# Output and FFN biases folded into the residuals on GpSimd, q/k bias matmuls moved after the cross-attention loop, and the attention copies rebalanced between ScalarE and VectorE

A Trainium2 kernel in raw Bass, reviewed for correctness before it was run.

## The reference

~~~python
import numpy as np
import jax
import jax.numpy as jnp
def _softmax(x, axis=-1):
    return jax.nn.softmax(x, axis=axis)
def _gelu(x):
    return jax.nn.gelu(x, approximate=True)
def _silu(x):
    return jax.nn.silu(x)
def _sigmoid(x):
    return jax.nn.sigmoid(x)
def _layernorm(x, axis=-1, eps=1e-05):
    m = jnp.mean(x, axis=axis, keepdims=True)
    v = jnp.var(x, axis=axis, keepdims=True)
    return (x - m) / jnp.sqrt(v + eps)
def _scatter_add(tgt, idx, src, axis=0):
    return tgt.at[idx].add(src)
def _segment_sum(src, seg, n):
    return jax.ops.segment_sum(src, seg, n)
kernel_name = 'mk_perceiver_d1_seqx_r4_26162e'
def setup_inputs(seed: int=0):
    np.random.seed(seed)
    _w = jnp.asarray
    def _rec_inputs():
        import jax
        import jax.numpy as jnp
        _rk = jax.random.key(seed)
        x = 2.818e-05 + 1 * jax.random.normal(jax.random.fold_in(_rk, 1), (1, 128, 256), jnp.float32)
        _lenS = 128 - jax.random.randint(jax.random.fold_in(_rk, 7), (1,), 0, max(1, 128 // 4) + 1, jnp.int32)
        _lenS2 = 12544 - jax.random.randint(jax.random.fold_in(_rk, 8), (1,), 0, max(1, 12544 // 4) + 1, jnp.int32)
        _ctx_1024P = jax.random.normal(jax.random.fold_in(_rk, 11), (1, 16, 256), jnp.float32)
        _ctx_1024c = jax.random.dirichlet(jax.random.fold_in(_rk, 511), 0.3 * jnp.ones((16,), jnp.float32), (1, 12544))
        _ctx_1024t = jnp.einsum('bsk,bkd->bsd', _ctx_1024c, _ctx_1024P)
        _ctx_1024t = _ctx_1024t * jax.lax.rsqrt(jnp.mean(jnp.square(_ctx_1024t)) + 1e-12) * 0.953939
        ctx_1024 = -0.000392918 + 0.999932 * (_ctx_1024t + 0.3 * jax.random.normal(jax.random.fold_in(_rk, 611), (1, 12544, 256), jnp.float32))
        return (x, ctx_1024)
    x, ctx_1024 = _rec_inputs()
    def _L0_xattn_setup():
        import jax, jax.numpy as jnp
        import numpy as np
        key = jax.random.key(seed)
        k1, k2 = jax.random.split(key)
        B, S_ENC, S_DEC, D = (8, 512, 512, 256)
        enc_outputs = jax.random.normal(k1, (B, S_ENC, D), dtype=jnp.float32)
        dec_outputs = jax.random.normal(k2, (B, S_DEC, D), dtype=jnp.float32)
        return {'enc_outputs': enc_outputs, 'dec_outputs': dec_outputs}
    _L0_xattn_all = _L0_xattn_setup()
    _L0_xattn_in = {k: v for k, v in _L0_xattn_all.items() if k in ()}
    del _L0_xattn_all
    def _L0_attn_setup():
        import jax, jax.numpy as jnp
        import numpy as np
        import math
        N_HEAD = 16
        key = jax.random.key(seed)
        k1, k2, k3, k4, k5 = jax.random.split(key, 5)
        B, T, C = (8, 256, 256)
        scale = 0.02
        return {'x': jax.random.normal(k1, (B, T, C), dtype=jnp.float32), 'w_attn': jax.random.normal(k2, (C, 3 * C), dtype=jnp.float32) * scale, 'b_attn': jax.random.normal(k3, (3 * C,), dtype=jnp.float32) * scale, 'w_proj': jax.random.normal(k4, (C, C), dtype=jnp.float32) * scale, 'b_proj': jax.random.normal(k5, (C,), dtype=jnp.float32) * scale}
    _L0_attn_all = _L0_attn_setup()
    _L0_attn_in = {k: v for k, v in _L0_attn_all.items() if k in ('w_attn', 'b_attn', 'w_proj', 'b_proj')}
    del _L0_attn_all
    def _L0_ffn_setup():
        import jax, jax.numpy as jnp
        import numpy as np
        key = jax.random.key(seed)
        k1, k2, k3, k4, k5 = jax.random.split(key, 5)
        d_in, d_out, r = (256, 256, 32)
        x = jax.random.normal(k1, (8, 2048, d_in), dtype=jnp.float32)
        W = jax.random.normal(k2, (d_out, d_in), dtype=jnp.float32) * (1.0 / np.sqrt(d_in))
        b = jax.random.normal(k3, (d_out,), dtype=jnp.float32) * 0.01
        V_r = jax.random.normal(k4, (d_in, r), dtype=jnp.float32) * (1.0 / np.sqrt(d_in))
        C = jax.random.normal(k5, (d_out, r), dtype=jnp.float32) * (1.0 / np.sqrt(r))
        return {'x': x, 'W': W, 'b': b, 'V_r': V_r, 'C': C}
    _L0_ffn_all = _L0_ffn_setup()
    _L0_ffn_in = {k: v for k, v in _L0_ffn_all.items() if k in ('W', 'b', 'V_r', 'C')}
    del _L0_ffn_all
    return {'x': x, 'ctx_1024': ctx_1024, 'L0_attn_w_attn': _L0_attn_in['w_attn'], 'L0_attn_b_attn': _L0_attn_in['b_attn'], 'L0_attn_w_proj': _L0_attn_in['w_proj'], 'L0_attn_b_proj': _L0_attn_in['b_proj'], 'L0_ffn_W': _L0_ffn_in['W'], 'L0_ffn_b': _L0_ffn_in['b'], 'L0_ffn_V_r': _L0_ffn_in['V_r'], 'L0_ffn_C': _L0_ffn_in['C']}
def reference(x, ctx_1024, L0_attn_w_attn, L0_attn_b_attn, L0_attn_w_proj, L0_attn_b_proj, L0_ffn_W, L0_ffn_b, L0_ffn_V_r, L0_ffn_C):
    import jax
    import jax.numpy as jnp
    def _L0_xattn_ref(enc_outputs, dec_outputs):
        import jax, jax.numpy as jnp
        import numpy as np
        a_t = jnp.einsum('bed,btd->bet', enc_outputs, dec_outputs)
        a_t = jax.nn.softmax(a_t, axis=-1)
        c_t = jnp.einsum('bet,bed->btd', a_t, enc_outputs)
        return c_t
    def _L0_attn_ref(x, w_attn, b_attn, w_proj, b_proj):
        import jax, jax.numpy as jnp
        import numpy as np
        import math
        N_HEAD = 16
        B, T, C = x.shape
        H = N_HEAD
        hd = C // H
        qkv = jnp.einsum('btc,cd->btd', x, w_attn) + b_attn
        q, k, v = jnp.split(qkv, 3, axis=-1)
        def heads(t):
            return t.reshape(B, T, H, hd).transpose(0, 2, 1, 3)
        q, k, v = (heads(q), heads(k), heads(v))
        att = jnp.einsum('bhqd,bhkd->bhqk', q, k) * (1.0 / math.sqrt(hd))
        causal = jnp.tril(jnp.ones((T, T), dtype=bool))
        att = jnp.where(causal, att, jnp.float32(-jnp.inf))
        att = jax.nn.softmax(att, axis=-1)
        y = jnp.einsum('bhqk,bhkd->bhqd', att, v)
        y = y.transpose(0, 2, 1, 3).reshape(B, T, C)
        return jnp.einsum('btc,cd->btd', y, w_proj) + b_proj
    def _L0_ffn_ref(x, W, b, V_r, C):
        import jax, jax.numpy as jnp
        import numpy as np
        base = jnp.einsum('bsd,od->bso', x, W) + b
        correction = jnp.einsum('bsr,or->bso', jnp.einsum('bsd,dr->bsr', x, V_r), C)
        return base + correction
    x = x + _L0_xattn_ref(ctx_1024, _layernorm(x, axis=-1))
    x = x + _L0_attn_ref(_layernorm(x, axis=-1), L0_attn_w_attn, L0_attn_b_attn, L0_attn_w_proj, L0_attn_b_proj)
    x = x + _L0_ffn_ref(_layernorm(x, axis=-1), L0_ffn_W, L0_ffn_b, L0_ffn_V_r, L0_ffn_C)
    return x
_drawn_inputs = setup_inputs
def setup_inputs(seed=0):
    import zlib
    import numpy as np
    out = dict(_drawn_inputs(seed))
    spreads = {}
    factors = {'L0_attn_w_attn': 8.0,
     'L0_attn_b_attn': 8.0,
     'L0_attn_w_proj': 8.0,
     'L0_attn_b_proj': 61.369,
     'L0_ffn_W': 8.0,
     'L0_ffn_b': 64.0,
     'L0_ffn_V_r': 8.0,
     'L0_ffn_C': 8.0}
    for name, (base, spread) in spreads.items():
        noise = np.random.default_rng([zlib.crc32(name.encode()), seed]).standard_normal(out[name].shape)
        drawn = base * np.exp(spread * noise) if base else spread * noise
        out[name] = jnp.asarray(drawn.astype(out[name].dtype))
    for name, factor in factors.items():
        out[name] = (out[name] * factor).astype(out[name].dtype)
    return out
~~~

## The kernel before

This version passed the check below.

~~~python
from contextlib import ExitStack
import concourse.bass as bass
from concourse import mybir
F32 = mybir.dt.float32
F32R = mybir.dt.float32r
BF16 = mybir.dt.bfloat16
ALU = mybir.AluOpType
ACT = mybir.ActivationFunctionType
AX_X = mybir.AxisListType.X
P = 128
NHEAD = 16
EPS = 1e-5
MASKED = -1e30
STEP = 2
UNROLL = 8
CHUNK = 4
RING = STEP * UNROLL
SLOTS = RING // CHUNK
LAG = 3
PEELED = 4
SPLITS = 4
def perceiver_kernel(nc, x, ctx_rows, ctx_cols, w_qk, b_qk, w_v, b_v, w_proj, b_proj,
                     w_ffn, b_ffn, v_r, c_t, out):
    T, D = x.shape
    DC = D // P
    TILES = ctx_rows.shape[1] // D
    STEPS = TILES // STEP
    LOADS = -(-TILES // CHUNK)
    HD = D // NHEAD
    GROUPS = 4
    HM = NHEAD // GROUPS
    R = v_r.shape[-1]
    HA = HD + 1
    SCALE = float(HD) ** -0.5
    assert T == P and TILES % STEP == 0 and RING % CHUNK == 0
    with ExitStack() as ctx:
        def sb(name, shape, dt=F32):
            return ctx.enter_context(nc.sbuf_tensor(name, shape, dt))
        def psum(name, shape):
            return ctx.enter_context(nc.psum_tensor(name, shape, F32))
        def sem(name):
            return ctx.enter_context(nc.semaphore(name))
        x0 = sb("x0", [P, D])
        x1 = sb("x1", [P, D])
        x2 = sb("x2", [P, D])
        x3 = sb("x3", [P, D])
        normed = sb("normed", [P, D])
        normed_t = sb("normed_t", [P, DC, P])
        query_t = sb("query_t", [P, DC, P])
        bn = sb("bn", [P, 6])
        mean_var = sb("mean_var", [P, 2])
        var_eps = sb("var_eps", [P, 1])
        zeros = sb("zeros", [P, P])
        minus_half = sb("minus_half", [P, 1])
        rstd = sb("rstd", [P, 1])
        rows_ring = sb("rows_ring", [P, RING, D])
        cols_ring = sb("cols_ring", [P, RING, DC, P])
        neg_max = sb("neg_max", [P, 2, STEP])
        exps = sb("exps", [P, 2, STEP, P])
        sums = sb("sums", [P, 2, STEP])
        inv_sums = sb("inv_sums", [P, 2, STEP])
        probs = sb("probs", [P, SPLITS, STEP, 2, P], F32R)
        rows_split = sb("rows_split", [P, SPLITS, STEP, 2, D], F32R)
        ident = sb("ident", [P, P])
        ident_bf = sb("ident_bf", [P, P], BF16)
        mask = sb("mask", [P, P], BF16)
        warm = sb("warm", [P, 512], BF16)
        ones = sb("ones", [1, P])
        blocks = sb("blocks", [HM, HM, P])
        wqk_sb = sb("wqk_sb", [P, DC, 2 * HM, P])
        bqk_sb = sb("bqk_sb", [HM, 2, P])
        wv_sb = sb("wv_sb", [P, DC, D])
        bv_sb = sb("bv_sb", [1, D])
        wproj_sb = sb("wproj_sb", [P, DC, D])
        bproj_sb = sb("bproj_sb", [1, D])
        wffn_sb = sb("wffn_sb", [P, DC, D])
        bffn_sb = sb("bffn_sb", [1, D])
        vr_sb = sb("vr_sb", [P, DC, R])
        ct_sb = sb("ct_sb", [R, D])
        q_t = sb("q_t", [P, HM, P])
        k_t = sb("k_t", [P, HM, P])
        v_ones = sb("v_ones", [P, NHEAD, HA])
        head_max = sb("head_max", [P, GROUPS, HM])
        shifted = sb("shifted", [P, GROUPS, HM, P])
        head_exp = sb("head_exp", [P, GROUPS, HM, P])
        head_exp_t = sb("head_exp_t", [P, GROUPS, HM, P])
        head_inv = sb("head_inv", [P, NHEAD])
        y = sb("y", [P, NHEAD, HD])
        y_t = sb("y_t", [P, DC, P])
        low_t = sb("low_t", [R, P])
        bank = [psum(f"bank{i}", [P, 512]) for i in range(8)]
        scores = [bank[0], bank[1]]
        weighted = bank[2]
        turn = bank[5]
        head_scores = [bank[0], bank[1], bank[3], bank[4]]
        q_ps, k_ps, v_ps = bank[7], bank[6], bank[2]
        exp_t_ps = [bank[7], bank[6], bank[5], bank[0]]
        y_ps = bank[2]
        proj_ps, low_ps, ffn_ps = bank[3], bank[0], bank[4]
        x_landed = sem("x_landed")
        bqk_landed = sem("bqk_landed")
        warm_ready = sem("warm_ready")
        rows_landed = [sem(f"rows_landed{i}") for i in range(SLOTS)]
        cols_landed = [sem(f"cols_landed{i}") for i in range(SLOTS)]
        weights_landed = sem("weights_landed")
        consts_ready = sem("consts_ready")
        pool_step = sem("pool_step")
        dve_step = sem("dve_step")
        stats_ready = sem("stats_ready")
        rstd_ready = sem("rstd_ready")
        normed_ready = sem("normed_ready")
        turned = sem("turned")
        turn_copied = sem("turn_copied")
        scores_ready = sem("scores_ready")
        max_ready = sem("max_ready")
        exps_ready = sem("exps_ready")
        probs_high = sem("probs_high")
        probs_ready = sem("probs_ready")
        rows_high = sem("rows_high")
        rows_ready = sem("rows_ready")
        summed = sem("summed")
        x1_ready = sem("x1_ready")
        qkv_ready = sem("qkv_ready")
        q_copied = sem("q_copied")
        k_copied = sem("k_copied")
        v_copied = sem("v_copied")
        head_scores_ready = sem("head_scores_ready")
        head_max_ready = sem("head_max_ready")
        shifted_ready = sem("shifted_ready")
        head_exp_ready = sem("head_exp_ready")
        exp_turned = sem("exp_turned")
        exp_t_copied = [sem(f"exp_t_copied{j}") for j in range(GROUPS)]
        y_summed = sem("y_summed")
        y_ready = sem("y_ready")
        y_turned = sem("y_turned")
        y_t_copied = sem("y_t_copied")
        proj_ready = sem("proj_ready")
        low_ready = sem("low_ready")
        low_copied = sem("low_copied")
        ffn_ready = sem("ffn_ready")
        x3_ready = sem("x3_ready")
        out_stored = sem("out_stored")
        weights = [(wqk_sb, w_qk), (wv_sb, w_v), (bv_sb, b_v),
                   (wproj_sb, w_proj), (bproj_sb, b_proj), (wffn_sb, w_ffn), (bffn_sb, b_ffn),
                   (vr_sb, v_r), (ct_sb, c_t)]
        NCONSTS = 8
        WARM_START, WARM_NORM, WARM_EXPS, WARM_Y = 11, 10, 6, 2
        block = ctx.enter_context(nc.Block())
        LOOPS = (STEPS - PEELED) // UNROLL
        def pipeline(eng, step):
            for s in range(PEELED):
                step(s, s)
            with eng.Fori(0, LOOPS) as i:
                for k in range(UNROLL):
                    step((PEELED + k) % UNROLL, UNROLL * i + (PEELED + k))
            for s in range(PEELED + LOOPS * UNROLL, STEPS + LAG):
                step(s % UNROLL, s)
        @block.sync
        def _(sp):
            sp.dma_start(x0[:], x).then_inc(x_landed, 16)
            sp.dma_start(bqk_sb[:], b_qk).then_inc(bqk_landed, 16)
            def load(slot, first, count, used):
                ring = slice(slot * CHUNK, slot * CHUNK + count)
                if used is not None:
                    sp.wait_ge(scores_ready, used)
                sp.dma_start(cols_ring[:, ring].rearrange("p t c e -> p (t c e)"),
                             ctx_cols[:, bass.ds(first * D, count * D)]).then_inc(cols_landed[slot], 16)
                if used is not None:
                    sp.wait_ge(rows_ready, used)
                sp.dma_start(rows_ring[:, ring].rearrange("p t d -> p (t d)"),
                             ctx_rows[:, bass.ds(first * D, count * D)]).then_inc(rows_landed[slot], 16)
            for n in range(SLOTS):
                load(n, n * CHUNK, CHUNK, None)
            full = TILES // CHUNK // SLOTS
            with sp.Fori(1, full) as i:
                for slot in range(SLOTS):
                    load(slot, i * RING + slot * CHUNK, CHUNK,
                         i * UNROLL + (slot * CHUNK // STEP - UNROLL + CHUNK // STEP))
            for n in range(full * SLOTS, LOADS):
                load(n % SLOTS, n * CHUNK, min(CHUNK, TILES - n * CHUNK), (n - SLOTS + 1) * CHUNK // STEP)
            for dst, src in weights:
                sp.dma_start(dst[:], src).then_inc(weights_landed, 16)
            sp.wait_ge(x3_ready, 1)
            sp.dma_start(out, x3[:]).then_inc(out_stored, 16)
            sp.wait_ge(out_stored, 16)
        @block.gpsimd
        def _(pool):
            pool.memset(ident[:], 0.0).then_inc(pool_step, 1)
            pool.memset(ident_bf[:], 0.0).then_inc(pool_step, 1)
            pool.memset(mask[:], 0.0).then_inc(pool_step, 1)
            pool.memset(blocks[:], 1.0).then_inc(pool_step, 1)
            pool.memset(minus_half[:], -0.5).then_inc(consts_ready, 1)
            pool.memset(ones[:], 1.0).then_inc(consts_ready, 1)
            pool.memset(zeros[:], 0.0).then_inc(consts_ready, 1)
            pool.memset(v_ones[:], 1.0).then_inc(consts_ready, 1)
            pool.wait_ge(pool_step, 4)
            pool.affine_select(out=ident[:], in_=ident[:], compare_op=ALU.not_equal, fill=1.0, base=0,
                               pattern=[[-1, P]], channel_multiplier=1).then_inc(consts_ready, 1)
            pool.affine_select(out=ident_bf[:], in_=ident_bf[:], compare_op=ALU.not_equal, fill=1.0, base=0,
                               pattern=[[-1, P]], channel_multiplier=1).then_inc(consts_ready, 1)
            pool.affine_select(out=mask[:], in_=mask[:], compare_op=ALU.is_ge, fill=MASKED, base=0,
                               pattern=[[-1, P]], channel_multiplier=1).then_inc(consts_ready, 1)
            pool.affine_select(out=blocks[:], in_=blocks[:], compare_op=ALU.is_equal, fill=0.0, base=0,
                               pattern=[[-1, HM], [0, P]], channel_multiplier=1).then_inc(consts_ready, 1)
            pool.wait_ge(consts_ready, NCONSTS)
            def inverse_std(n):
                pool.wait_ge(stats_ready, n + 1)
                pool.tensor_tensor(rstd[:], var_eps[:], minus_half[:], ALU.pow).then_inc(rstd_ready, 1)
            def step(k, s):
                if isinstance(s, int) and s >= STEPS:
                    return
                b = k % SPLITS
                pool.wait_ge(rows_high, s + 1)
                pool.tensor_tensor(rows_split[:, b, :, 1, :], rows_ring[:, k * STEP:(k + 1) * STEP, :],
                                   rows_split[:, b, :, 0, :].bitcast(F32), ALU.subtract).then_inc(rows_ready, 1)
            inverse_std(0)
            pipeline(pool, step)
            inverse_std(1)
            inverse_std(2)
        @block.tensor
        def _(pe):
            def turn_normed(n):
                pe.wait_ge(normed_ready, n + 1)
                for c in range(DC):
                    last = pe.transpose(turn[:, c * P:(c + 1) * P], normed[:, c * P:(c + 1) * P], ident[:])
                last.then_inc(turned, 1)
            def step(k, s):
                static = isinstance(s, int)
                if not static or s < STEPS:
                    if k % (CHUNK // STEP) == 0:
                        slot = k * STEP // CHUNK
                        pe.wait_ge(cols_landed[slot], 16 * (s // UNROLL + 1) if static
                                   else 2 * s + (16 - 2 * k))
                    if not static or s >= 2:
                        pe.wait_ge(exps_ready, s - 1)
                    for t in range(STEP):
                        for c in range(DC):
                            last = pe.matmul(scores[k % 2][:, t * P:(t + 1) * P],
                                             cols_ring[:, k * STEP + t, c, :], query_t[:, c, :],
                                             start=(c == 0), stop=(c == DC - 1))
                    last.then_inc(scores_ready, 1)
                if not static or s >= LAG:
                    b = k - LAG
                    pe.wait_ge(probs_ready, s - LAG + 1)
                    pe.wait_ge(rows_ready, s - LAG + 1)
                    for t in range(STEP):
                        pe.matmul(weighted[:], probs[:, b % SPLITS, t, 0, :],
                                  rows_split[:, b % SPLITS, t].rearrange("p i d -> p (i d)"),
                                  start=False, stop=False, skip_group_check=True)
                        last = pe.matmul(weighted[:, 0:D], probs[:, b % SPLITS, t, 1, :],
                                         rows_split[:, b % SPLITS, t, 0, :], start=False,
                                         stop=(static and s == STEPS + LAG - 1 and t == STEP - 1),
                                         skip_group_check=True)
                    last.then_inc(summed, 1)
            def keep_warm(count):
                for _ in range(count):
                    pe.matmul(turn[:], warm[:, 0:P], warm[:], start=True, stop=True)
            def mask_scores(j):
                pe.matmul(head_scores[j][:], ident_bf[:], mask[:].unsqueeze(1).to_broadcast([P, HM, P]),
                          start=True, stop=False, skip_group_check=True)
            pe.wait_ge(warm_ready, 1)
            keep_warm(WARM_START)
            pe.wait_ge(consts_ready, NCONSTS)
            mask_scores(2)
            mask_scores(3)
            pe.wait_ge(bqk_landed, 16)
            for i, ps in enumerate((q_ps, k_ps)):
                pe.matmul(ps[:], bqk_sb[:, i, :], blocks[:].rearrange("p m t -> p (m t)"),
                          start=True, stop=False, skip_group_check=True)
            turn_normed(0)
            pe.matmul(weighted[:, 0:D], ident[:], x0[:], start=True, stop=False, skip_group_check=True)
            pe.matmul(weighted[:, D:2 * D], zeros[:], x0[:], start=False, stop=False, skip_group_check=True)
            pe.wait_ge(turn_copied, 1)
            pipeline(pe, step)
            pe.wait_ge(exps_ready, STEPS)
            mask_scores(0)
            mask_scores(1)
            pe.wait_ge(weights_landed, 16 * len(weights))
            keep_warm(WARM_NORM)
            pe.wait_ge(x1_ready, 1)
            pe.matmul(v_ps[:, 0:D], ones[:], bv_sb[:], start=True, stop=False, skip_group_check=True)
            turn_normed(1)
            pe.wait_ge(turn_copied, 2)
            for i, ps in enumerate((q_ps, k_ps)):
                for m in range(HM):
                    for c in range(DC):
                        last = pe.matmul(ps[:, m * P:(m + 1) * P], wqk_sb[:, c, i * HM + m, :], normed_t[:, c, :],
                                         start=False, stop=(c == DC - 1), skip_group_check=True)
                last.then_inc(qkv_ready, 1)
            pe.wait_ge(q_copied, 1)
            pe.wait_ge(k_copied, 1)
            for j in range(GROUPS):
                rows = slice(32 * j, 32 * j + HD)
                for m in range(HM):
                    last = pe.matmul(head_scores[j][:, m * P:(m + 1) * P], q_t[rows, m, :], k_t[rows, m, :],
                                     start=False, stop=True, skip_group_check=True)
                last.then_inc(head_scores_ready, 1)
            for c in range(DC):
                last = pe.matmul(v_ps[:, 0:D], normed_t[:, c, :], wv_sb[:, c, :], start=False,
                                 stop=(c == DC - 1), skip_group_check=True)
            last.then_inc(qkv_ready, 1)
            keep_warm(WARM_EXPS)
            def weigh_values(j):
                pe.wait_ge(exp_t_copied[j], 1)
                if j == 0:
                    pe.wait_ge(v_copied, 1)
                for m in range(HM):
                    h = m * GROUPS + j
                    last = pe.matmul(y_ps[:, h * HA:(h + 1) * HA], head_exp_t[:, j, m, :], v_ones[:, h, :],
                                     start=True, stop=True, skip_group_check=True)
                last.then_inc(y_summed, 1)
            for j in range(GROUPS):
                pe.wait_ge(head_exp_ready, j + 1)
                for m in range(HM):
                    last = pe.transpose(exp_t_ps[j][:, m * P:(m + 1) * P], head_exp[:, j, m, :], ident[:])
                last.then_inc(exp_turned, 1)
                if j == GROUPS - 1:
                    pe.matmul(proj_ps[:, 0:D], ones[:], bproj_sb[:], start=True, stop=False, skip_group_check=True)
                    pe.matmul(ffn_ps[:, 0:D], ones[:], bffn_sb[:], start=True, stop=False, skip_group_check=True)
                if j >= 1:
                    weigh_values(j - 1)
            weigh_values(GROUPS - 1)
            keep_warm(WARM_Y)
            pe.wait_ge(y_ready, 1)
            for c in range(DC):
                last = pe.transpose(turn[:, c * P:(c + 1) * P],
                                    y[:].rearrange("p h d -> p (h d)")[:, c * P:(c + 1) * P], ident[:])
            last.then_inc(y_turned, 1)
            pe.wait_ge(y_t_copied, 1)
            for c in range(DC):
                last = pe.matmul(proj_ps[:, 0:D], y_t[:, c, :], wproj_sb[:, c, :], start=False,
                                 stop=(c == DC - 1), skip_group_check=True)
            last.then_inc(proj_ready, 1)
            keep_warm(WARM_NORM)
            turn_normed(2)
            pe.wait_ge(turn_copied, 3)
            for c in range(DC):
                last = pe.matmul(low_ps[0:R, 0:P], vr_sb[:, c, :], normed_t[:, c, :], start=(c == 0),
                                 stop=(c == DC - 1))
            last.then_inc(low_ready, 1)
            for c in range(DC):
                pe.matmul(ffn_ps[:, 0:D], normed_t[:, c, :], wffn_sb[:, c, :], start=False, stop=False,
                          skip_group_check=True)
            pe.wait_ge(low_copied, 1)
            pe.matmul(ffn_ps[:, 0:D], low_t[:], ct_sb[:], start=False, stop=True,
                      skip_group_check=True).then_inc(ffn_ready, 1)
        @block.scalar
        def _(act):
            def exp_step(k, s):
                static = isinstance(s, int)
                if static and s >= STEPS:
                    return
                if k % (CHUNK // STEP) == 0:
                    slot = k * STEP // CHUNK
                    act.wait_ge(rows_landed[slot], 16 * (s // UNROLL + 1) if static else 2 * s + (16 - 2 * k))
                if not static or s >= SPLITS:
                    act.wait_ge(summed, s - (SPLITS - 1))
                act.copy(rows_split[:, k % SPLITS, :, 0, :], rows_ring[:, k * STEP:(k + 1) * STEP, :])\
                   .then_inc(rows_high, 1)
                b = k % 2
                act.wait_ge(max_ready, s + 1)
                if not static or s >= 2:
                    act.wait_ge(probs_ready, s - 1)
                for t in range(STEP):
                    last = act.activation(exps[:, b, t, :], scores[b][:, t * P:(t + 1) * P], ACT.Exp,
                                          bias=neg_max[:, b, t:t + 1], accum_out=sums[:, b, t:t + 1])
                last.then_inc(exps_ready, 1)
            pipeline(act, exp_step)
            act.wait_ge(qkv_ready, 2)
            act.copy(k_t[:].rearrange("p m t -> p (m t)"), k_ps[:]).then_inc(k_copied, 1)
            act.wait_ge(qkv_ready, 3)
            act.copy(v_ones[:, :, 0:HD], v_ps[:, 0:D].rearrange("p (h d) -> p h d", h=NHEAD)).then_inc(v_copied, 1)
            for j in range(GROUPS):
                if j % 2 == 0:
                    act.wait_ge(head_max_ready, j // 2 + 1)
                    for m in range(HM):
                        last = act.activation(head_exp[:, j, m, :], head_scores[j][:, m * P:(m + 1) * P], ACT.Exp,
                                              bias=head_max[:, j, m:m + 1], scale=SCALE)
                    last.then_inc(head_exp_ready, 1)
                else:
                    act.wait_ge(shifted_ready, j // 2 + 1)
                    act.activation(head_exp[:, j], shifted[:, j], ACT.Exp, scale=SCALE).then_inc(head_exp_ready, 1)
            act.wait_ge(exp_turned, GROUPS)
            act.copy(head_exp_t[:, GROUPS - 1].rearrange("p m q -> p (m q)"), exp_t_ps[GROUPS - 1][:])\
               .then_inc(exp_t_copied[GROUPS - 1], 1)
            act.wait_ge(low_ready, 1)
            act.copy(low_t[:], low_ps[0:R, 0:P]).then_inc(low_copied, 1)
        @block.vector
        def _(dve):
            link_count = [0]
            def link(ins):
                link_count[0] += 1
                ins.then_inc(dve_step, 1)
                dve.wait_ge(dve_step, link_count[0])
            def layer_norm(n, src):
                link(dve.bn_stats(bn[:], src[:]))
                link(dve.bn_aggr(mean_var[:], bn[:]))
                dve.tensor_scalar(var_eps[:], mean_var[:, 1:2], EPS, None, ALU.add).then_inc(stats_ready, 1)
                dve.wait_ge(rstd_ready, n + 1)
                dve.tensor_scalar(normed[:], src[:], mean_var[:, 0:1], rstd[:, 0:1], ALU.subtract, ALU.mult)\
                   .then_inc(normed_ready, 1)
            def copy_turn(n, dst):
                dve.wait_ge(turned, n + 1)
                dve.tensor_copy(dst[:].rearrange("p c t -> p (c t)"), turn[:, 0:D]).then_inc(turn_copied, 1)
            dve.memset(warm[:], 0.0).then_inc(warm_ready, 1)
            dve.wait_ge(x_landed, 16)
            layer_norm(0, x0)
            copy_turn(0, query_t)
            links_before = link_count[0]
            def step(k, s):
                static = isinstance(s, int)
                normalizes = (not static or s >= 1) and not (static and s > STEPS)
                if normalizes:
                    b, pb = (k - 1) % 2, (k - 1) % SPLITS
                    dve.wait_ge(exps_ready, s)
                    dve.reciprocal(inv_sums[:, b, :], sums[:, b, :]).then_inc(dve_step, 1)
                if not static or s < STEPS:
                    dve.wait_ge(scores_ready, s + 1)
                    dve.tensor_reduce(neg_max[:, k % 2, :],
                                      scores[k % 2][:, 0:STEP * P].rearrange("p (t q) -> p t q", q=P),
                                      AX_X, ALU.max, negate=True).then_inc(max_ready, 1)
                if normalizes:
                    if not static or s > SPLITS:
                        dve.wait_ge(summed, s - SPLITS)
                    dve.wait_ge(dve_step, s + links_before)
                    for t in range(STEP):
                        dve.tensor_scalar(probs[:, pb, t, 0, :], exps[:, b, t, :], inv_sums[:, b, t:t + 1],
                                          None, ALU.mult).then_inc(probs_high, 1)
                    for t in range(STEP):
                        dve.wait_ge(probs_high, STEP * s - (STEP - 1 - t))
                        last = dve.scalar_tensor_tensor(probs[:, pb, t, 1, :], exps[:, b, t, :],
                                                        inv_sums[:, b, t:t + 1], probs[:, pb, t, 0, :].bitcast(F32),
                                                        ALU.mult, ALU.subtract)
                    last.then_inc(probs_ready, 1)
            pipeline(dve, step)
            link_count[0] += STEPS
            dve.wait_ge(summed, STEPS)
            link(dve.tensor_copy(x0[:], weighted[:, D:2 * D]))
            dve.tensor_tensor(x1[:], weighted[:, 0:D], x0[:], ALU.add).then_inc(x1_ready, 1)
            dve.wait_ge(x1_ready, 1)
            layer_norm(1, x1)
            copy_turn(1, normed_t)
            dve.wait_ge(qkv_ready, 1)
            dve.tensor_copy(q_t[:].rearrange("p m t -> p (m t)"), q_ps[:]).then_inc(q_copied, 1)
            def copy_exp_t(j):
                dve.wait_ge(exp_turned, j + 1)
                dve.tensor_copy(head_exp_t[:, j].rearrange("p m q -> p (m q)"), exp_t_ps[j][:])\
                   .then_inc(exp_t_copied[j], 1)
            for j in range(GROUPS):
                dve.wait_ge(head_scores_ready, j + 1)
                s_view = head_scores[j][:].rearrange("p (m k) -> p m k", k=P)
                if j % 2 == 0:
                    link(dve.tensor_reduce(head_max[:, j, :], s_view, AX_X, ALU.max, negate=True))
                    dve.tensor_scalar(head_max[:, j, :], head_max[:, j, :], SCALE, None, ALU.mult)\
                       .then_inc(head_max_ready, 1)
                else:
                    link(dve.tensor_reduce(head_max[:, j, :], s_view, AX_X, ALU.max))
                    dve.tensor_tensor(shifted[:, j], s_view,
                                      head_max[:, j, :].unsqueeze(2).to_broadcast([P, HM, P]),
                                      ALU.subtract).then_inc(shifted_ready, 1)
                    if j == 1:
                        copy_exp_t(0)
            copy_exp_t(1)
            copy_exp_t(2)
            dve.wait_ge(y_summed, GROUPS)
            y_view = y_ps[:, 0:NHEAD * HA].rearrange("p (h a) -> p h a", a=HA)
            link(dve.reciprocal(head_inv[:], y_view[:, :, HD]))
            dve.tensor_tensor(y[:], y_view[:, :, 0:HD], head_inv[:].unsqueeze(2).to_broadcast([P, NHEAD, HD]),
                              ALU.mult).then_inc(y_ready, 1)
            dve.wait_ge(y_turned, 1)
            dve.tensor_copy(y_t[:].rearrange("p c t -> p (c t)"), turn[:, 0:D]).then_inc(y_t_copied, 1)
            dve.wait_ge(proj_ready, 1)
            link(dve.tensor_tensor(x2[:], proj_ps[:, 0:D], x1[:], ALU.add))
            layer_norm(2, x2)
            copy_turn(2, normed_t)
            dve.wait_ge(ffn_ready, 1)
            dve.tensor_tensor(x3[:], ffn_ps[:, 0:D], x2[:], ALU.add).then_inc(x3_ready, 1)
def kernel(**inputs):
    import numpy as np
    import concourse.bacc as bacc
    from concourse import mybir as mb
    from concourse.bass_utils import run_bass_kernel_spmd
    x = np.asarray(inputs["x"])[0]
    context = np.asarray(inputs["ctx_1024"])[0]
    w_attn = np.asarray(inputs["L0_attn_w_attn"])
    b_attn = np.asarray(inputs["L0_attn_b_attn"])
    D = x.shape[1]
    DC, TILES, HD, GROUPS, HM = D // P, context.shape[0] // P, D // NHEAD, 4, NHEAD // 4
    def chunked(w):
        return np.ascontiguousarray(w.reshape(-1, P, w.shape[-1]).transpose(1, 0, 2))
    def padded(w):
        heads = w[:, 0:2 * D].reshape(-1, 2 * HM, GROUPS, HD)
        return np.pad(heads, ((0, 0), (0, 0), (0, 0), (0, 32 - HD))).reshape(-1, 2 * HM * P)
    tiles = context.reshape(TILES, P, DC, P)
    arrays = {
        "x": x,
        "ctx_rows": tiles.transpose(1, 0, 2, 3).reshape(P, TILES * D),
        "ctx_cols": tiles.transpose(3, 0, 2, 1).reshape(P, TILES * D),
        "w_qk": chunked(padded(w_attn)).reshape(P, DC, 2 * HM, P),
        "b_qk": padded(b_attn[None]).reshape(2, HM, P).transpose(1, 0, 2),
        "w_v": chunked(w_attn[:, 2 * D:]),
        "b_v": b_attn[None, 2 * D:],
        "w_proj": chunked(np.asarray(inputs["L0_attn_w_proj"])),
        "b_proj": np.asarray(inputs["L0_attn_b_proj"])[None],
        "w_ffn": chunked(np.asarray(inputs["L0_ffn_W"]).T),
        "b_ffn": np.asarray(inputs["L0_ffn_b"])[None],
        "v_r": chunked(np.asarray(inputs["L0_ffn_V_r"])),
        "c_t": np.asarray(inputs["L0_ffn_C"]).T,
    }
    arrays = {f"{name}_dram": np.ascontiguousarray(a) for name, a in arrays.items()}
    nc = bacc.Bacc("TRN2", target_bir_lowering=False, num_devices=1)
    args = [nc.dram_tensor(name, a.shape, mb.dt.from_np(a.dtype), kind="ExternalInput").ap()
            for name, a in arrays.items()]
    out = nc.dram_tensor("out_dram", x.shape, mb.dt.from_np(x.dtype), kind="ExternalOutput").ap()
    perceiver_kernel(nc, *args, out)
    result = run_bass_kernel_spmd(nc, [arrays], core_ids=[0])
    return result.results[0]["out_dram"][None]
~~~

## The change

The change shortens the tail of the kernel. The projection and FFN biases arrive broadcast over all partitions, and GpSimd adds them to the residuals off the critical path, so PE no longer seeds `proj_ps` and `ffn_ps` with bias matmuls. The q/k bias load joins the other weights, and its matmuls run after the long context loop. The PSUM evacuations of the transposed head exponentials are shared between ScalarE and VectorE, and the filler matmul counts are retuned.

~~~diff
--- before.py
+++ after.py
@@ -42,8 +42,10 @@
             return ctx.enter_context(nc.semaphore(name))
         x0 = sb("x0", [P, D])
         x1 = sb("x1", [P, D])
         x2 = sb("x2", [P, D])
+        x1_bias = sb("x1_bias", [P, D])
+        x2_bias = sb("x2_bias", [P, D])
         x3 = sb("x3", [P, D])
         normed = sb("normed", [P, D])
         normed_t = sb("normed_t", [P, DC, P])
         query_t = sb("query_t", [P, DC, P])
@@ -71,11 +73,11 @@
         bqk_sb = sb("bqk_sb", [HM, 2, P])
         wv_sb = sb("wv_sb", [P, DC, D])
         bv_sb = sb("bv_sb", [1, D])
         wproj_sb = sb("wproj_sb", [P, DC, D])
-        bproj_sb = sb("bproj_sb", [1, D])
+        bproj_sb = sb("bproj_sb", [P, D])
         wffn_sb = sb("wffn_sb", [P, DC, D])
-        bffn_sb = sb("bffn_sb", [1, D])
+        bffn_sb = sb("bffn_sb", [P, D])
         vr_sb = sb("vr_sb", [P, DC, R])
         ct_sb = sb("ct_sb", [R, D])
         q_t = sb("q_t", [P, HM, P])
         k_t = sb("k_t", [P, HM, P])
@@ -97,9 +99,8 @@
         exp_t_ps = [bank[7], bank[6], bank[5], bank[0]]
         y_ps = bank[2]
         proj_ps, low_ps, ffn_ps = bank[3], bank[0], bank[4]
         x_landed = sem("x_landed")
-        bqk_landed = sem("bqk_landed")
         warm_ready = sem("warm_ready")
         rows_landed = [sem(f"rows_landed{i}") for i in range(SLOTS)]
         cols_landed = [sem(f"cols_landed{i}") for i in range(SLOTS)]
         weights_landed = sem("weights_landed")
@@ -119,8 +120,11 @@
         rows_high = sem("rows_high")
         rows_ready = sem("rows_ready")
         summed = sem("summed")
         x1_ready = sem("x1_ready")
+        x1_bias_ready = sem("x1_bias_ready")
+        x2_ready = sem("x2_ready")
+        x2_bias_ready = sem("x2_bias_ready")
         qkv_ready = sem("qkv_ready")
         q_copied = sem("q_copied")
         k_copied = sem("k_copied")
         v_copied = sem("v_copied")
@@ -139,13 +143,13 @@
         low_copied = sem("low_copied")
         ffn_ready = sem("ffn_ready")
         x3_ready = sem("x3_ready")
         out_stored = sem("out_stored")
-        weights = [(wqk_sb, w_qk), (wv_sb, w_v), (bv_sb, b_v),
-                   (wproj_sb, w_proj), (bproj_sb, b_proj), (wffn_sb, w_ffn), (bffn_sb, b_ffn),
+        weights = [(wqk_sb, w_qk), (bqk_sb, b_qk), (wv_sb, w_v), (bv_sb, b_v),
+                   (wproj_sb, w_proj), (bproj_sb, b_proj.to_broadcast([P, D])), (wffn_sb, w_ffn), (bffn_sb, b_ffn.to_broadcast([P, D])),
                    (vr_sb, v_r), (ct_sb, c_t)]
         NCONSTS = 8
-        WARM_START, WARM_NORM, WARM_EXPS, WARM_Y = 11, 10, 6, 2
+        WARM_START, WARM_X, WARM_NORM1, WARM_NORM2, WARM_Y = 4, 2, 3, 6, 1
         block = ctx.enter_context(nc.Block())
         LOOPS = (STEPS - PEELED) // UNROLL
         def pipeline(eng, step):
             for s in range(PEELED):
@@ -157,9 +161,8 @@
                 step(s % UNROLL, s)
         @block.sync
         def _(sp):
             sp.dma_start(x0[:], x).then_inc(x_landed, 16)
-            sp.dma_start(bqk_sb[:], b_qk).then_inc(bqk_landed, 16)
             def load(slot, first, count, used):
                 ring = slice(slot * CHUNK, slot * CHUNK + count)
                 if used is not None:
                     sp.wait_ge(scores_ready, used)
@@ -215,9 +218,14 @@
                                    rows_split[:, b, :, 0, :].bitcast(F32), ALU.subtract).then_inc(rows_ready, 1)
             inverse_std(0)
             pipeline(pool, step)
             inverse_std(1)
+            pool.wait_ge(x1_ready, 1)
+            pool.wait_ge(weights_landed, 16 * len(weights))
+            pool.tensor_tensor(x1_bias[:], x1[:], bproj_sb[:], ALU.add).then_inc(x1_bias_ready, 1)
             inverse_std(2)
+            pool.wait_ge(x2_ready, 1)
+            pool.tensor_tensor(x2_bias[:], x2[:], bffn_sb[:], ALU.add).then_inc(x2_bias_ready, 1)
         @block.tensor
         def _(pe):
             def turn_normed(n):
                 pe.wait_ge(normed_ready, n + 1)
@@ -262,12 +270,9 @@
             keep_warm(WARM_START)
             pe.wait_ge(consts_ready, NCONSTS)
             mask_scores(2)
             mask_scores(3)
-            pe.wait_ge(bqk_landed, 16)
-            for i, ps in enumerate((q_ps, k_ps)):
-                pe.matmul(ps[:], bqk_sb[:, i, :], blocks[:].rearrange("p m t -> p (m t)"),
-                          start=True, stop=False, skip_group_check=True)
+            keep_warm(WARM_X)
             turn_normed(0)
             pe.matmul(weighted[:, 0:D], ident[:], x0[:], start=True, stop=False, skip_group_check=True)
             pe.matmul(weighted[:, D:2 * D], zeros[:], x0[:], start=False, stop=False, skip_group_check=True)
             pe.wait_ge(turn_copied, 1)
@@ -275,11 +280,14 @@
             pe.wait_ge(exps_ready, STEPS)
             mask_scores(0)
             mask_scores(1)
             pe.wait_ge(weights_landed, 16 * len(weights))
-            keep_warm(WARM_NORM)
+            for i, ps in enumerate((q_ps, k_ps)):
+                pe.matmul(ps[:], bqk_sb[:, i, :], blocks[:].rearrange("p m t -> p (m t)"),
+                          start=True, stop=False, skip_group_check=True)
             pe.wait_ge(x1_ready, 1)
             pe.matmul(v_ps[:, 0:D], ones[:], bv_sb[:], start=True, stop=False, skip_group_check=True)
+            keep_warm(WARM_NORM1)
             turn_normed(1)
             pe.wait_ge(turn_copied, 2)
             for i, ps in enumerate((q_ps, k_ps)):
                 for m in range(HM):
@@ -298,9 +306,8 @@
             for c in range(DC):
                 last = pe.matmul(v_ps[:, 0:D], normed_t[:, c, :], wv_sb[:, c, :], start=False,
                                  stop=(c == DC - 1), skip_group_check=True)
             last.then_inc(qkv_ready, 1)
-            keep_warm(WARM_EXPS)
             def weigh_values(j):
                 pe.wait_ge(exp_t_copied[j], 1)
                 if j == 0:
                     pe.wait_ge(v_copied, 1)
@@ -313,11 +320,8 @@
                 pe.wait_ge(head_exp_ready, j + 1)
                 for m in range(HM):
                     last = pe.transpose(exp_t_ps[j][:, m * P:(m + 1) * P], head_exp[:, j, m, :], ident[:])
                 last.then_inc(exp_turned, 1)
-                if j == GROUPS - 1:
-                    pe.matmul(proj_ps[:, 0:D], ones[:], bproj_sb[:], start=True, stop=False, skip_group_check=True)
-                    pe.matmul(ffn_ps[:, 0:D], ones[:], bffn_sb[:], start=True, stop=False, skip_group_check=True)
                 if j >= 1:
                     weigh_values(j - 1)
             weigh_values(GROUPS - 1)
             keep_warm(WARM_Y)
@@ -327,24 +331,22 @@
                                     y[:].rearrange("p h d -> p (h d)")[:, c * P:(c + 1) * P], ident[:])
             last.then_inc(y_turned, 1)
             pe.wait_ge(y_t_copied, 1)
             for c in range(DC):
-                last = pe.matmul(proj_ps[:, 0:D], y_t[:, c, :], wproj_sb[:, c, :], start=False,
-                                 stop=(c == DC - 1), skip_group_check=True)
+                last = pe.matmul(proj_ps[:, 0:D], y_t[:, c, :], wproj_sb[:, c, :], start=(c == 0),
+                                 stop=(c == DC - 1))
             last.then_inc(proj_ready, 1)
-            keep_warm(WARM_NORM)
+            keep_warm(WARM_NORM2)
             turn_normed(2)
             pe.wait_ge(turn_copied, 3)
             for c in range(DC):
                 last = pe.matmul(low_ps[0:R, 0:P], vr_sb[:, c, :], normed_t[:, c, :], start=(c == 0),
                                  stop=(c == DC - 1))
             last.then_inc(low_ready, 1)
             for c in range(DC):
-                pe.matmul(ffn_ps[:, 0:D], normed_t[:, c, :], wffn_sb[:, c, :], start=False, stop=False,
-                          skip_group_check=True)
+                pe.matmul(ffn_ps[:, 0:D], normed_t[:, c, :], wffn_sb[:, c, :], start=(c == 0), stop=False)
             pe.wait_ge(low_copied, 1)
-            pe.matmul(ffn_ps[:, 0:D], low_t[:], ct_sb[:], start=False, stop=True,
-                      skip_group_check=True).then_inc(ffn_ready, 1)
+            pe.matmul(ffn_ps[:, 0:D], low_t[:], ct_sb[:], start=False, stop=True).then_inc(ffn_ready, 1)
         @block.scalar
         def _(act):
             def exp_step(k, s):
                 static = isinstance(s, int)
@@ -367,10 +369,12 @@
                 last.then_inc(exps_ready, 1)
             pipeline(act, exp_step)
             act.wait_ge(qkv_ready, 2)
             act.copy(k_t[:].rearrange("p m t -> p (m t)"), k_ps[:]).then_inc(k_copied, 1)
-            act.wait_ge(qkv_ready, 3)
-            act.copy(v_ones[:, :, 0:HD], v_ps[:, 0:D].rearrange("p (h d) -> p h d", h=NHEAD)).then_inc(v_copied, 1)
+            def copy_exp_t(j):
+                act.wait_ge(exp_turned, j + 1)
+                act.copy(head_exp_t[:, j].rearrange("p m q -> p (m q)"), exp_t_ps[j][:])\
+                   .then_inc(exp_t_copied[j], 1)
             for j in range(GROUPS):
                 if j % 2 == 0:
                     act.wait_ge(head_max_ready, j // 2 + 1)
                     for m in range(HM):
@@ -379,11 +383,14 @@
                     last.then_inc(head_exp_ready, 1)
                 else:
                     act.wait_ge(shifted_ready, j // 2 + 1)
                     act.activation(head_exp[:, j], shifted[:, j], ACT.Exp, scale=SCALE).then_inc(head_exp_ready, 1)
-            act.wait_ge(exp_turned, GROUPS)
-            act.copy(head_exp_t[:, GROUPS - 1].rearrange("p m q -> p (m q)"), exp_t_ps[GROUPS - 1][:])\
-               .then_inc(exp_t_copied[GROUPS - 1], 1)
+                if j == 0:
+                    act.wait_ge(qkv_ready, 3)
+                    act.copy(v_ones[:, :, 0:HD], v_ps[:, 0:D].rearrange("p (h d) -> p h d", h=NHEAD)).then_inc(v_copied, 1)
+                if j == 2:
+                    copy_exp_t(1)
+            copy_exp_t(3)
             act.wait_ge(low_ready, 1)
             act.copy(low_t[:], low_ps[0:R, 0:P]).then_inc(low_copied, 1)
         @block.vector
         def _(dve):
@@ -459,9 +466,8 @@
                                       head_max[:, j, :].unsqueeze(2).to_broadcast([P, HM, P]),
                                       ALU.subtract).then_inc(shifted_ready, 1)
                     if j == 1:
                         copy_exp_t(0)
-            copy_exp_t(1)
             copy_exp_t(2)
             dve.wait_ge(y_summed, GROUPS)
             y_view = y_ps[:, 0:NHEAD * HA].rearrange("p (h a) -> p h a", a=HA)
             link(dve.reciprocal(head_inv[:], y_view[:, :, HD]))
@@ -469,13 +475,16 @@
                               ALU.mult).then_inc(y_ready, 1)
             dve.wait_ge(y_turned, 1)
             dve.tensor_copy(y_t[:].rearrange("p c t -> p (c t)"), turn[:, 0:D]).then_inc(y_t_copied, 1)
             dve.wait_ge(proj_ready, 1)
-            link(dve.tensor_tensor(x2[:], proj_ps[:, 0:D], x1[:], ALU.add))
+            dve.wait_ge(x1_bias_ready, 1)
+            dve.tensor_tensor(x2[:], proj_ps[:, 0:D], x1_bias[:], ALU.add).then_inc(x2_ready, 1)
+            dve.wait_ge(x2_ready, 1)
             layer_norm(2, x2)
             copy_turn(2, normed_t)
             dve.wait_ge(ffn_ready, 1)
-            dve.tensor_tensor(x3[:], ffn_ps[:, 0:D], x2[:], ALU.add).then_inc(x3_ready, 1)
+            dve.wait_ge(x2_bias_ready, 1)
+            dve.tensor_tensor(x3[:], ffn_ps[:, 0:D], x2_bias[:], ALU.add).then_inc(x3_ready, 1)
 def kernel(**inputs):
     import numpy as np
     import concourse.bacc as bacc
     from concourse import mybir as mb
~~~

## The check

The check is the build for the chip, then a run in the instruction-level simulator with its race detector on. The run must end, and the outputs must be finite and agree with the reference within bounds. The ways it can end:

A. it passes
B. a data race: two accesses to the same memory (SBUF, PSUM or DRAM) that nothing orders, a PSUM bank conflict among them
C. a semaphore race: a wait that different increments can meet, or an increment or clear that is not ordered with a wait and can change what the wait sees
D. deadlock or hang: instructions wait on each other for ever, whether the build finds the cycle, the simulator stops, or the run times out
E. NaN or inf turns up in an output or on the way
F. wrong values: finite, but they differ from the reference by more than the check allows
G. a read of memory that was never written or still holds another tile's data, or an access out of bounds
H. the build refuses the kernel: no space, an operand or instruction that the hardware rules do not allow, or a check of the builder such as low-precision accumulation
I. the chip stops the program with an error

## The review, before the run

**Bias residuals.**
- `x1_bias` is written by GpSimd after `pool.wait_ge(x1_ready, 1)` and the full `weights_landed` wait. VectorE reads it after `dve.wait_ge(x1_bias_ready, 1)`.
- `x2_bias` follows the same pattern through `x2_ready` and `x2_bias_ready`. `x1` and `x2` are each written once, so no later write can overtake GpSimd's reads.
- `x2` lost its `link`, but `x2_ready` is waited on before `bn_stats`. `link_count` no longer counts it, so `dve_step` still agrees.
- The algebra holds: x2 = proj + (x1 + b_proj) and x3 = ffn + (x2 + b_ffn).

**Weights.**
- The list now has ten DMAs, so both waits need 160, which only all ten completions can reach.
- `bqk_sb` is read only by PE, after that wait.
- `b_proj.to_broadcast([P, D])` repeats a DRAM source row with a contiguous last dimension. The destination is the full `[P, D]` tile, so GpSimd reads no unwritten partition.

**GpSimd order.** `inverse_std(1)`, the x1 add, `inverse_std(2)`, then the x2 add. `stats_ready` 3 needs x2, which needs `x1_bias_ready`, and that add precedes `inverse_std(2)`. There is no cycle. The weight loads depend only on loop progress, which GpSimd has already finished.

**Attention handshake, the place deserving least trust.**
- ScalarE runs: exp 0, v copy (`qkv_ready` 3), exp 1, exp 2, copy 1 (`exp_turned` 2), exp 3, copy 3 (`exp_turned` 4).
- PE finishes the v matmuls before its first `head_exp_ready` wait, so the v copy cannot block.
- `exp_turned` 2 needs only `head_exp_ready` 2. PE posts it before `weigh_values(0)`, which needs VectorE copy 0 (`exp_turned` 1) and `v_copied`.
- `weigh_values(1)` needs ScalarE copy 1, which lies after exp 2. Exp 2 needs `head_max_ready` 2, produced by VectorE after copy 0.
- `head_exp_ready` 4 needs exp 3, after copy 1. VectorE posts `shifted_ready` 2 before waiting in copy 2. Every wait resolves, and each `exp_t_copied[j]` still gets exactly one increment.

**PSUM banks.**
- Bank 2: the v bias follows `x1_ready`. Head sums wait for `v_copied`, and VectorE reads them after `y_summed` 4.
- Bank 3: projection follows `head_exp_ready` 4, so the ScalarE and VectorE reads of `head_scores[2]` are over.
- Bank 4: VectorE's last read precedes `shifted_ready` 2, then exp 3, then PE's wait.
- Bank 5: `keep_warm(WARM_Y)` follows `exp_t_copied[2]`. `WARM_NORM2` follows `y_t_copied`. `WARM_NORM1` follows the loop, long after `turn_copied` 1. `WARM_X` precedes the first transpose.
- Banks 6 and 7: the moved q/k bias matmuls have no earlier reader. Transposes into them follow `q_copied` and `k_copied`.
- Bank 0: transpose 3 follows exp 0 and its reduction. `low_ps` follows `exp_t_copied[3]`.

**Accumulation.** Projection starts at c=0 and stops at c=1. FFN starts at c=0, and its c=1 and low-rank matmuls accumulate into the same columns with no other start in bank 4. The Trainium skill's "PSUM — Partial Sum Buffer" says a starting matmul clears the bank's written bits and overwrites, so old head scores do not enter. The group check is now on for these chains. Their partition and column extents match within each chain, and the earlier matmuls in banks 3 and 4 all carry `skip_group_check=True`. The passing version already made checked starts in bank 0 after the same mask pattern.

**Space and numerics.** Two extra `[P, D]` float tiles cost 2 KiB per partition; the widened bias tiles should cost nothing new, since an allocation reserves its bytes on all partitions. Two semaphores are added net. GpSimd adds in float32, so only summation order changes. Loop counts (98 tiles, 49 steps, 5 rolled trips) are untouched.

Residual doubts are the group check on the reused banks and the builder's handling of the broadcast source.

Chances: A 91%, B 2%, C 1%, D 1%, E 0.5%, F 1%, G 0.5%, H 2.5%, I 0.5%.

Forecast: A

## The result

The version passed the check.

## Which parts matter

Each of these was run through the same check:

- the change without its part at lines 342 to 385 (from `pe.matmul(ffn_ps[:, 0:D], normed_t[:, c, :], wffn_sb[:, c, :], start=F`) of the kernel before: deadlocked ("DeadlockException: Deadlock detected! / simulate(): machine quiescent with 47 timeline(s) still parked — deadlock: /   core 0 I-1091: parked on SemWait { wait: SyncWait { sync_type: semaphore, id: 144, ant_name: Some("y_summed"), wait_mode: sem_ge_imm, wait_value: Some(4), wait_reg: None }, receive_overhead_ns: 7 }")

## Why

The version holds because each moved piece of work still has one producer, and each wait is met by work that stands earlier.

**Head-exponential copies (riskiest).** `weigh_values(j)` waits for `pe.wait_ge(exp_t_copied[j], 1)`, so each j needs a copy.
- VectorE now copies 0 and 2. ScalarE copies 1 (`if j == 2: copy_exp_t(1)`) and 3 (`copy_exp_t(3)`).
- ScalarE's copy 1 waits for `exp_turned` 2. PE posts that after the j=1 transposes and before `weigh_values(0)`. Those transposes need only `head_exp_ready` 2, which ScalarE has already passed.
- The moved v copy waits for `qkv_ready` 3. PE posts it before its first `head_exp_ready` wait.

The run with lines 342 to 385 left out shows that the two halves of the move belong together. ScalarE then has its old code, which copies only group 3, while VectorE has already lost `copy_exp_t(1)`. Nobody increments `exp_t_copied[1]`.
- PE in code order: the j=2 transposes post `exp_turned` 3, then `weigh_values(1)` waits for that increment.
- VectorE in code order: `copy_exp_t(2)` is met by `exp_turned` 3, then comes `dve.wait_ge(y_summed, GROUPS)`. Only `weigh_values(0)` has posted, so `y_summed` stands at 1.
- VectorE waits for PE, and PE waits for a copy no engine issues. The message names `y_summed` and `wait_value: Some(4)`, which fits.

**PSUM starts without a seed.** Banks 3 and 4 hold finished head scores. `start=(c == 0)` on the projection and FFN chains overwrites the columns they use, and the later matmuls of each chain add. Had the FFN kept `start=False` without its bias seed, it would have added onto old scores (not run as such: the left-out run has that line, but stops before PE reaches it).

**Bias residuals.** GpSimd reads `x1` after `pool.wait_ge(x1_ready, 1)`, and `bproj_sb` after all ten weight loads, 160 increments. VectorE waits for `x1_bias_ready` and `x2_bias_ready` before each sum. The x1 add precedes `inverse_std(2)`; placed after it, VectorE would wait for `x1_bias_ready` before making `x2`, and GpSimd for statistics of that `x2` (not run). `dve.wait_ge(x2_ready, 1)` replaces the old `link`; without it `bn_stats` would follow the write of `x2` with no wait (not run).

**Late q/k bias.** The two matmuls now follow `weights_landed`, which includes `bqk_sb`, and precede `turn_normed(1)` and the accumulating q/k matmuls. Banks 6 and 7 have no earlier user. Placed after those matmuls, their `start=True` would wipe the products (not run).

**Fillers.** `keep_warm` writes only bank 5. `WARM_Y` follows `weigh_values(3)`, hence `exp_t_copied[2]`. `WARM_NORM2` follows `y_t_copied`.

**Not settled.** The pass establishes the whole version. The one left-out run bears only on the copy hand-over, although its part also holds the FFN start flags and the move of the v copy. The message prints one of 47 parked timelines, so PE's position is read from the code. No run tests whether the new group checks, the widened bias tiles or the new filler counts are needed.

## On a chip

The pass says nothing about whether the new filler counts keep the tensor engine's clock up: the Trainium skill's "TensorE: Matmul & The Clock Gate" describes a free-running activity window, so the effect varies from run to run. It also leaves open what the GpSimd additions cost: by the Trainium skill's "SBUF — State Buffer" they can block on the port shared with VectorE. No chip run is shown.

## The review in hindsight

The forecast was right. The deciding step was the attention handshake, which the review named as the place deserving least trust. It laid out ScalarE's new sequence, matched each wait to a PE or VectorE post that stands earlier, and concluded that "each `exp_t_copied[j]` still gets exactly one increment". The left-out run confirms that this was the right place to count: with ScalarE's half missing, group 1 has no copy and the kernel stops.

The bank-by-bank pass and the GpSimd ordering argument agree with the result, though no run tests them separately. The doubts it kept, the group check on reused banks and the broadcast source, did not materialise. No real flaw stands out.

## What to carry to other kernels

When a copy moves from one engine to another, count the increments of its semaphore over both engines: a deletion on one side without the addition on the other leaves the consumer waiting for ever. The tool may name a wait further downstream (`y_summed`) than the increment that is missing, so follow it back through the producer's own waits. When a seeding matmul is removed from a PSUM bank that has been used before, check that the first remaining matmul of the chain starts the group, because without a start it adds wherever the written bits are still set, and check that no other group is still open in that bank, because a start clears its bits too.
